# A change to a kernel

A Trainium2 kernel in raw Bass. Each change is traced through the code before it is run; then its result is given, and at the end why.

## The inputs

The reference program's inputs, by name, type and shape:

~~~text
x: float32 [8, 64, 512]
ctx_1024: float32 [8, 1601, 512]
L0_xattn_Wq: float32 [512, 512]
L0_xattn_bq: float32 [512]
L0_xattn_Wk: float32 [512, 512]
L0_xattn_bk: float32 [512]
L0_xattn_Wv: float32 [512, 512]
L0_xattn_bv: float32 [512]
L0_attn_Wq: float32 [512, 512]
L0_attn_Wk: float32 [512, 512]
L0_attn_Wv: float32 [512, 512]
L0_attn_gq: float32 [32]
L0_attn_gk: float32 [32]
L0_attn_Wo: float32 [512, 512]
L0_attn_bo: float32 [512]
L0_attn_ln_w: float32 [512]
L0_attn_ln_b: float32 [512]
L0_ffn_gate_w: float32 [8, 512]
L0_ffn_w_gate: float32 [8, 256, 512]
L0_ffn_w_up: float32 [8, 256, 512]
L0_ffn_w_down: float32 [8, 512, 256]
~~~

## The kernel

This version passes the check below. Parts that the changes do not touch are left out, as marked.

~~~python
from contextlib import ExitStack
import concourse.bass as bass
from concourse import mybir
B, S, D = 8, 64, 512
KEYS = 1601
P = 128
DC = D // P
PAIRS = B // 2
FULL = KEYS // P
TAIL = KEYS - FULL * P
KT = FULL + 1
GT = 2
GROUPS = -(-KT // GT)
CHUNKS = [(0, 4), (4, 8), (8, FULL), (FULL, KT)]
NCH = len(CHUNKS)
HEADS, HD = 16, 32
HPC = P // HD
THRESH, SHARP = 0.29514, 15.0
EPS = 1e-5
NORM_EPS = 1e-12
E, I = 8, 256
IC = I // P
SLOTS = P
EROWS = 512
MAXR = -(-EROWS // SLOTS)
OWN = 2
NVEC = 4
ROWV = 2 * D + 2 * HD
STEPS = ("sum", "on", "y", "norm", "a2", "v", "q", "graw", "k", "kT", "turn", "align0", "align1", "gT", "col", "o", "hnorm", "h", "route", "rank")
BY_SCORES = {0: ("sum",), 1: ("on",), 2: ("y",), 3: ("norm",), 4: ("a2",), 5: ("v",), 6: ("q", "graw", "k"), 7: ("kT",), 8: ("turn",),
             10: ("align0", "align1"), 12: ("gT",), 13: ("col",)}
BY_MAX = ("o",)
BY_SUMS = {1: ("hnorm", "h"), 2: ("route",), 3: ("rank",)}
LAST_SCORES = {0: ("sum",), 1: ("on",), 2: ("y",), 3: ("norm",), 5: ("a2",), 6: ("v",), 8: ("q", "graw")}
LAST_MAX = ("k",)
LAST_SUMS = {0: ("kT",), 2: ("turn",)}
_B, _L = PAIRS - 2, PAIRS - 1
ENDING = ((_L, "sum"), (_B, "align0"), (_B, "align1"), (_L, "on"), (_B, "gT"), (_B, "col"), (_L, "y"), (_L, "norm"), (_B, "o"),
# ... lines 39 to 41 left out
MAX_AT = {5: 0, 9: 1, 13: 2}
MOVES = KT + NCH // 2
AFTER = dict(zip(STEPS, STEPS[1:] + ("end",)))
LINKS = {"sum": 1, "y": 2, "q": 1, "k": 1, "o": 2, "route": 5, "rank": 2}
LINK_AT = {}
ATT_LINKS = 0
# ... lines 48 to 50 left out
LINK_AT["end"] = ATT_LINKS
SOFT_LINKS = NCH + 2
COUNT_LINKS = 3
ROUND_LINKS = 3 + E
def program(nc, A):
    f32, f16, i32 = mybir.dt.float32, mybir.dt.float16, mybir.dt.int32
    ALU, ACT, AX = mybir.AluOpType, mybir.ActivationFunctionType, mybir.AxisListType
    scale = float(D) ** -0.5
    ctx = ExitStack()
    with ctx:
        def sb(name, shape, dt=f32):
            return ctx.enter_context(nc.sbuf_tensor(name + "_sb", shape, dt))
        def sem(name):
            return ctx.enter_context(nc.semaphore(name))
        CTX = sb("CTX", [P, 2 * KT * D])
        ctxb = CTX[:, :].rearrange("p (k t d) -> p k t d", k=2, t=KT)
        CT = sb("CT", [P, 2 * 2 * DC * GT * P])
        ctxT = CT[:, :].rearrange("p (a k c n) -> p a k c n", a=2, k=2, c=DC)
        iotaS = CT[:, 0:E * SLOTS]
        PR = sb("PR", [P, KEYS + KT * P])
        prow = PR[:, 0:KEYS]
        probs = PR[:, KEYS:KEYS + KT * P].rearrange("p (t q) -> p t q", t=KT)
        pick = PR[:, 0:PAIRS * E * SLOTS // 2].bitcast(f16).rearrange("p (a n) -> p a n", a=PAIRS)
        QK = sb("QK", [P, DC * B * S])
        qk = QK[:, :].rearrange("p (c n) -> p c n", c=DC)
# ... lines 76 to 78 left out
        WV = sb("WV", [P, DC * D])
        wv = WV[:, :].rearrange("p (c n) -> p c n", c=DC)
        AW = sb("AW", [P, 3 * DC * D])
        awq, awk, awv = (AW[:, i * DC * D:(i + 1) * DC * D].rearrange("p (c n) -> p c n", c=DC) for i in range(3))
        AO = sb("AO", [P, DC * D])
        awo = AO[:, :].rearrange("p (c n) -> p c n", c=DC)
        WQK = sb("WQK", [P, 2 * DC * D])
        wq = WQK[:, 0:DC * D].rearrange("p (c n) -> p c n", c=DC)
# ... lines 87 to 89 left out
        XW = DC * 2 * I + IC * D
        FF = sb("FF", [P, OWN * XW])
        xall = AW[:, 0:PAIRS * D].rearrange("p (a d) -> p a d", a=PAIRS)
        xn = AW[:, PAIRS * D:2 * PAIRS * D].rearrange("p (a d) -> p a d", a=PAIRS)
        xnT = AW[:, 2 * PAIRS * D:3 * PAIRS * D].rearrange("p (c n) -> p c n", c=DC)
        qpT = AO[:, :].rearrange("p (c n) -> p c n", c=DC)
# ... lines 96 to 102 left out
        def tile(name):
            return sb(name, [P, D])
        qcur = sb("qcur", [P, DC, P])
# ... lines 106 to 117 left out
        vec = sb("vec", [P, NVEC, DC])
# ... lines 119 to 121 left out
        before = sb("before", [P, P], f16)
        ones16 = sb("ones16", [P, P], f16)
        token = sb("token", [P, PAIRS], f16)
# ... lines 125 to 130 left out
        call = sb("call", [P, PAIRS])
        ccur = sb("ccur", [P, 1])
# ... lines 133 to 142 left out
        onehot = sb("onehot", [P, E], f16)
        onesum = sb("onesum", [P, E], f16)
        slot = sb("slot", [P, PAIRS])
        cnt = sb("cnt", [P, 16])
# ... lines 147 to 149 left out
        tok = sb("tok", [SLOTS, 3, E])
        idxg = sb("idxg", [SLOTS, E], i32)
        idxs = sb("idxs", [SLOTS, E], i32)
        def bank(name, n=1):
            return ctx.enter_context(nc.psum_tensor(name, [P, n * 512], f32))
        TR = [bank("TR0"), bank("TR1")]
        SC = bank("SC", 3)
        ST = bank("ST")
        AB = [bank("A0"), bank("A1")]
        def is_last(p):
            return isinstance(p, int) and p == PAIRS - 1
        def places_of(p):
            if is_last(p):
                return x1_l, vs_l, rawT_l, normT_l, XR_l, TR[0], TR[1]
            return x1_own, vs_own, rawT_own, normT_own, XR_own, AB[0], AB[1]
        def gate_up(e):
            return AB[e % 2][:, 0:2 * IC * SLOTS].rearrange("p (m n) -> p m n", m=2 * IC)
        chunk_scores = [SC[:, lo * P:hi * P] for lo, hi in CHUNKS[:-1]] + [ST[:, 0:TAIL]]
        down_bank = [SC[:, 0:D], SC[:, D:2 * D]]
        scratch = nc.dram_tensor("rows", (B * S, 2 * D), f32, kind="Internal").ap()
        names = """passed x_in0 x_in1 wq_in wkT_in vec_in rowv_in wv_in aq_in ak_in av_in awo_in gwT_in
            half_made part_made const_made bias_made ln0_eps ln0_pow xn_made xnT_turned xnT_act xnT_dve
            qp_made qp_moved qk_made qk_moved c_made c_moved gmul gred masks_zeroed
            qcur_made turned0 turned1 moved0 moved1 scored shift_made exp_made pv_chunk rsum_made on_made on_turned pvt_made
            x_loaded xbv_made y_made x1_made x1b_made var1 pow1
            a2_made ratio_made a2_turned rawT_made normT_made v_made v_moved q_made q_sq ssq powq qh_made
            k_made k_sq ssk powk k_moved graw_made graw_moved gates_made vp_made q_turned qmask_act qmask_dve
            k_turned kT_made al_made scaled_made res_made resbd_made col_made gq_made gq_turned gqT_made cgT_made
            o_made x2_made var3 pow3 h_made h_turned hT_made lg_made top_made en_made hot_made
            xr_made xr_free rank_made sum_hot slot_made iota_made count_made rounds_made
            pick_made tok_made idx_made x_turned xT_moved gu_made gate_made act_made y2_made yout_made
            pro_chain soft_chain att_chain round_chain""".split()
        s = {n: sem(n) for n in names}
        s_ctx = [[sem(f"ctx_in{k}{c}") for c in range(NCH)] for k in range(2)]
# ... lines 184 to 187 left out
        def earlier(eng, name, n):
            if not isinstance(n, int) or n > 0:
                eng.wait_ge(s[name], n)
        def earlier_last(eng, name, n):
            if isinstance(n, int) and n > 0:
                eng.wait_ge(s[name], n)
        def settle(eng):
            eng.sem_inc(s["passed"], 1)
        def turned_bank(bank):
            return bank[:, :].rearrange("p (c n) -> p c n", c=DC)
        def move_keys(eng, copy, p, k, t):
            if t >= KT:
                return
            grp, w = t // GT, P if t < FULL else TAIL
            eng.wait_ge(s[f"turned{k}"], MOVES * p + t + 1)
            earlier(eng, "scored", GROUPS * p + (grp - 1 if grp else 0))
            copy(ctxT[:, grp % 2, k, :, (t % GT) * P:(t % GT) * P + w], turned_bank(TR[k])[:, :, 0:w]).then_inc(s[f"moved{k}"], 1)
        def move_numerators(eng, copy, p, c):
            lo, hi = CHUNKS[c]
            w = P if c < NCH - 1 else TAIL
            eng.wait_ge(s[f"turned{c % 2}"], MOVES * p + KT + c // 2 + 1)
            copy(probs[0:w, lo:hi, :], TR[c % 2][0:w, 0:(hi - lo) * P].rearrange("p (t q) -> p t q", q=P)).then_inc(s[f"moved{c % 2}"], 1)
        @block.sync
        def _(sp):
            def load_ctx(b, k, c):
                lo, hi = CHUNKS[c]
                if c < NCH - 1:
                    src = A["ctx"][bass.ds(b, 1), 0:FULL * P, :].rearrange("a (p t) d -> p (a t) d", t=FULL)[:, lo:hi, :]
                    sp.dma_start(ctxb[:, k, lo:hi, :], src).then_inc(s_ctx[k][c], 16)
                else:
                    src = A["ctx"][bass.ds(b, 1), FULL * P:KEYS, :].rearrange("a p d -> p (a d)")
                    sp.dma_start(ctxb[0:TAIL, k, FULL, :], src).then_inc(s_ctx[k][c], 16)
            def load_pair(p):
                for c in range(NCH):
                    earlier(sp, "pv_chunk", NCH * (p - 1) + c + 1)
                    for k in range(2):
                        load_ctx(2 * p + k, k, c)
            def load_weight(dst, name, signal):
                sp.dma_start(dst, A[name].rearrange("(c p) n -> p c n", p=P)).then_inc(s[signal], 16)
            def load_expert(e):
                sp.dma_start(wgu[e], A["wgu"][e]).then_inc(s_w[e], 16)
                sp.dma_start(wdn[e], A["wdn"][e]).then_inc(s_w[e], 16)
            def load_x(p):
                earlier(sp, "x1_made", p)
                sp.dma_start(xrow[:, :], A["x"][bass.ds(p * P, P), :]).then_inc(s["x_loaded"], 16)
            def store_rows(p):
                sp.wait_ge(s["xr_made"], p + 1)
                sp.dma_start(scratch[bass.ds(p * P, P), :], places_of(p)[4][:, :]).then_inc(s["xr_free"], 16)
            sp.sem_inc(s["xr_free"], 16)
            for i in range(2):
                sp.dma_start(xall[:, 2 * i:2 * i + 2, :], A["x"][2 * i * P:(2 * i + 2) * P, :].rearrange("(a p) d -> p a d", p=P)).then_inc(s[f"x_in{i}"], 16)
            load_weight(wq, "wq", "wq_in")
            load_weight(wkT, "wkT", "wkT_in")
            load_x(0)
            load_pair(0)
            load_weight(wv, "wv", "wv_in")
            sp.wait_ge(s["qk_made"], DC)
            sp.wait_ge(s["c_made"], 1)
            load_weight(awq, "awq", "aq_in")
            load_weight(awk, "awk", "ak_in")
            load_weight(awv, "awv", "av_in")
            load_weight(awo, "awo", "awo_in")
            load_pair(1)
            for e in range(OWN):
                load_expert(e)
            with sp.Fori(1, PAIRS - 1) as p:
                load_x(p)
                load_pair(p + 1)
                store_rows(p - 1)
            load_x(PAIRS - 1)
            sp.wait_ge(s["pv_chunk"], NCH * PAIRS)
            for e in range(OWN, OWN + 4):
                load_expert(e)
            sp.wait_ge(s["y_made"], PAIRS)
            load_expert(OWN + 4)
            sp.wait_ge(s["col_made"], PAIRS)
            load_expert(E - 1)
            store_rows(PAIRS - 2)
            store_rows(PAIRS - 1)
            sp.wait_ge(s["xr_free"], 16 * PAIRS + 16)
        @block.gpsimd
        def _(pool):
# ... lines 270 to 286 left out
            g.iota(token[:], pattern=[[P, PAIRS]], base=1, channel_multiplier=1,
                   allow_small_or_imprecise_dtypes=True).then_inc(s["const_made"], 1)
            pool.dma_start(vec[:], A["vec"]).then_inc(s["vec_in"], 16)
            pool.dma_start(rowv[:], A["rowv"].partition_broadcast(P)).then_inc(s["rowv_in"], 16)
            pool.dma_start(gwT[:], A["gwT"]).then_inc(s["gwT_in"], 16)
            for i in range(2):
                pool.wait_ge(s["ln0_eps"], i + 1)
                g.tensor_tensor(rstd[:, 2 * i:2 * i + 2], rstd[:, 2 * i:2 * i + 2], nhalf[:, 0:2], ALU.pow).then_inc(s["ln0_pow"], 1)
            def pair_inputs(p):
                pool.wait_ge(s["qk_moved"], DC)
                pool.wait_ge(s["c_moved"], 1)
                earlier(pool, "scored", GROUPS * p)
                earlier(pool, "shift_made", p)
                g.tensor_copy(qcur[:], qk[:, :, bass.ds(p * P, P)]).then_inc(s["qcur_made"], 1)
                g.tensor_copy(ccur[:], call[:, bass.ds(p, 1)]).then_inc(s["qcur_made"], 1)
            def add_bv(p):
                pool.wait_ge(s["x_loaded"], 16 * p + 16)
                g.tensor_tensor(xrow[:], xrow[:], bv, ALU.add).then_inc(s["xbv_made"], 1)
            def attention(p, step):
                x1, vs, rawT, normT, XR, A0, A1 = places_of(p)
                if step == "norm":
                    pool.wait_ge(s["half_made"], 3)
                    pool.wait_ge(s["var1"], 3 * p + 3)
                    g.tensor_tensor(rstd[:, 0:3], rstd[:, 0:3], halves[:], ALU.pow).then_inc(s["pow1"], 1)
                elif step == "a2":
                    pool.wait_ge(s["a2_made"], p + 1)
                    g.tensor_tensor(x1[:, :], x1[:, :], bo, ALU.add).then_inc(s["x1b_made"], 1)
                elif step == "q":
                    pool.wait_ge(s["ssq"], p + 1)
                    g.tensor_tensor(rn[:, 0:HEADS], ss[:, 0:HEADS], nhalf[:, 0:HEADS], ALU.pow).then_inc(s["powq"], 1)
                elif step == "k":
                    pool.wait_ge(s["ssk"], p + 1)
                    g.tensor_tensor(rn[:, HEADS:], ss[:, HEADS:], nhalf[:, HEADS:], ALU.pow).then_inc(s["powk"], 1)
                elif step == "turn":
                    pool.wait_ge(s["gates_made"], p + 1)
                    pool.wait_ge(s["v_moved"], p + 1)
                    v3 = vs[:, :].rearrange("p (h d) -> p h d", h=HEADS)
                    g.tensor_tensor(v3, v3, gates[:, HEADS:].unsqueeze(2).to_broadcast([P, HEADS, HD]), ALU.mult).then_inc(s["vp_made"], 1)
                elif step == "hnorm":
                    pool.wait_ge(s["var3"], p + 1)
                    g.tensor_tensor(rstd[:, 3:4], rstd[:, 3:4], nhalf[:, 0:1], ALU.pow).then_inc(s["pow3"], 1)
                elif step == "rank":
                    pool.wait_ge(s["rank_made"], p + 1)
                    g.tensor_tensor(onesum[:], onesum[:], onehot[:], ALU.add).then_inc(s["sum_hot"], 1)
            pair_inputs(0)
            pool.wait_ge(s["rowv_in"], 16)
            pool.wait_ge(s["aq_in"], 16)
            pool.wait_ge(s["ak_in"], 16)
            for n in range(2 * DC):
# ... lines 336 to 338 left out
                if n >= 2:
                    pool.wait_ge(s["gred"], n - 1)
                g.tensor_tensor((sq, kh)[n % 2][:, :].rearrange("p (h d) -> p h d", h=HEADS), w, gv, ALU.mult).then_inc(s["gmul"], 1)
            pool.wait_ge(s["qk_made"], DC)
            g.memset(WQK[:], 0.0).then_inc(s["masks_zeroed"], 1)
            with pool.Fori(1, PAIRS - 1) as p:
                pair_inputs(p)
                add_bv(p - 1)
                for step in STEPS:
                    attention(p - 1, step)
            pair_inputs(PAIRS - 1)
            add_bv(PAIRS - 2)
            for step in STEPS[:STEPS.index("turn") + 1]:
                attention(PAIRS - 2, step)
            add_bv(PAIRS - 1)
            pool.wait_ge(s["scored"], GROUPS * PAIRS)
            g.iota(iotaS.rearrange("p (e i) -> p e i", e=E), pattern=[[EROWS, E], [1, SLOTS]], base=0, **loose).then_inc(s["iota_made"], 1)
            for p, step in ENDING:
                attention(p, step)
            pool.wait_ge(s["rounds_made"], 1)
            nr = pool.value_load(rounds[0:1, 0:1], min_val=1, max_val=MAXR)
            pool.wait_ge(s["xr_free"], 16 * PAIRS + 16)
            with pool.Fori(0, nr) as r:
                pool.wait_ge(s["idx_made"], 2 * r + 2)
                settle(pool)
                for e in range(E):
                    g.indirect_dma_start(out=got[e], out_offset=None, in_=scratch[:, :],
                                         in_offset=bass.IndirectOffsetOnAxis(ap=idxg[:, e:e + 1], axis=0)).then_inc(s_got[e], 16)
                for e in range(E):
                    pool.wait_ge(s["yout_made"], E * r + e + 1)
                    settle(pool)
                    g.indirect_dma_start(out=A["out"][:, :], out_offset=bass.IndirectOffsetOnAxis(ap=idxs[:, e:e + 1], axis=0),
                                         in_=yout[e % 2][0:SLOTS, :], in_offset=None,
                                         bounds_check=B * S - 1, oob_is_err=False).then_inc(s_stored[e % 2], 16)
                for i in range(2):
                    pool.wait_ge(s_stored[i], 16 * (E // 2) * (r + 1))
                settle(pool)
        @block.scalar
        def _(act):
            a = nc.scalar
            for t in range(0, PAIRS, 2):
                act.wait_ge(s["xnT_turned"], t + 1)
                a.copy(xnT[:, :, t * P:(t + 1) * P], turned_bank(TR[0])).then_inc(s["xnT_act"], 1)
            act.wait_ge(s["vec_in"], 16)
            for m in range(DC):
                act.wait_ge(s["qp_made"], m + 1)
                a.activation(qpT[:, m, :], AB[m % 2][:, :], ACT.Identity, bias=vec[:, 0, m:m + 1]).then_inc(s["qp_moved"], 1)
            for m in range(DC):
                act.wait_ge(s["qk_made"], m + 1)
                a.copy(qk[:, m, :], AB[m % 2][:, :]).then_inc(s["qk_moved"], 1)
            act.wait_ge(s["c_made"], 1)
            a.copy(call[:], ST[:, 0:PAIRS]).then_inc(s["c_moved"], 1)
            def exponentials(p):
                act.wait_ge(s["shift_made"], p + 1)
                earlier(act, "pv_chunk", NCH * p)
                for c, (lo, hi) in enumerate(CHUNKS):
                    keys = slice(lo * P, min(hi * P, KEYS))
                    a.activation(prow[:, keys], chunk_scores[c], ACT.Exp, bias=mx[:, NCH + 2:NCH + 3], scale=scale,
                                 accum_out=esum[:, c:c + 1]).then_inc(s["exp_made"], 1)
            def attention(p, step):
                x1, vs, rawT, normT, XR, A0, A1 = places_of(p)
                if step == "sum":
                    act.wait_ge(s["rsum_made"], p + 1)
                    act.wait_ge(s["pv_chunk"], NCH * (p + 1))
                    a.activation(on[:], ST[:, :], ACT.Identity, scale=esum[:, NCH + 1:NCH + 2]).then_inc(s["on_made"], 1)
                elif step == "on":
                    act.wait_ge(s["on_turned"], p + 1)
                    a.copy(rawT[:, :, :], turned_bank(A1)).then_inc(s["pvt_made"], 1)
                elif step == "a2":
                    act.wait_ge(s["a2_turned"], p + 1)
                    a.copy(rawT[:, :, :], turned_bank(A1)).then_inc(s["rawT_made"], 1)
                elif step == "v":
                    act.wait_ge(s["v_made"], p + 1)
                    act.wait_ge(s["ratio_made"], p + 1)
                    a.activation(vs[:, :], A0[:, :], ACT.Identity, scale=ratio[:, 0:1]).then_inc(s["v_moved"], 1)
                elif step == "q":
                    act.wait_ge(s["q_made"], p + 1)
                    a.activation(sq[:], A1[:, :], ACT.Square).then_inc(s["q_sq"], 1)
                elif step == "k":
                    act.wait_ge(s["k_made"], p + 1)
                    a.copy(kh[:], A0[:, :]).then_inc(s["k_moved"], 1)
                    act.wait_ge(s["ssq"], p + 1)
                    a.activation(sq[:], A0[:, :], ACT.Square).then_inc(s["k_sq"], 1)
                elif step == "graw":
                    act.wait_ge(s["graw_made"], p + 1)
                    a.copy(graw[:], ST[:, 0:2 * HEADS]).then_inc(s["graw_moved"], 1)
                elif step == "kT":
                    act.wait_ge(s["k_turned"], p + 1)
                    a.copy(rawT[:, :, :], turned_bank(A0)).then_inc(s["kT_made"], 1)
                elif step == "turn":
                    act.wait_ge(s["q_turned"], p + 1)
                    for j in range(2):
                        q = slice(HD * j, HD * (j + 1))
                        a.copy(qmask[q, :, j, :], turned_bank(A1)[q, :, :]).then_inc(s["qmask_act"], 1)
                    act.wait_ge(s["gates_made"], p + 1)
                    a.copy(gq[:, :].rearrange("p (h d) -> p h d", h=HEADS),
                           gates[:, 0:HEADS].unsqueeze(2).to_broadcast([P, HEADS, HD])).then_inc(s["gq_made"], 1)
                elif step in ("align0", "align1"):
                    half = int(step[-1])
                    act.wait_ge(s["scaled_made"], 2 * p + half + 1)
                    a.activation(res[:, 2 * half:2 * half + 2, :], res[:, 2 * half:2 * half + 2, :], ACT.Tanh,
                                 scale=SHARP / 2, bias=tbias[:, 0:1]).then_inc(s["res_made"], 1)
                elif step == "gT":
                    act.wait_ge(s["gq_turned"], p + 1)
                    a.copy(gqT, turned_bank(A1)).then_inc(s["gqT_made"], 1)
                elif step == "h":
                    act.wait_ge(s["h_turned"], p + 1)
                    a.copy(normT[:, :, :], turned_bank(A1)).then_inc(s["hT_made"], 1)
                elif step == "route":
                    act.wait_ge(s["top_made"], p + 1)
                    a.activation(sm[:, 2:3], sm[:, 0:1], ACT.Exp, scale=-1.0).then_inc(s["en_made"], 1)
            act.wait_ge(s["bias_made"], 1)
            for t in range(KT):
                move_keys(act, a.copy, 0, 0, t)
            exponentials(0)
            for c in range(0, NCH, 2):
                move_numerators(act, a.copy, 0, c)
            def pair(p, by_scores, by_max, by_sums):
# ... lines 457 to 485 left out
        def _(dve):
            v = nc.vector
            def linker(name, base):
                n = [0]
                def step(ins, settled=False):
                    n[0] += 1
                    ins.then_inc(s[name], 1)
                    dve.wait_ge(s[name], base + n[0])
                    if settled:
                        settle(dve)
                return step, n
# ... lines 497 to 510 left out
                v.tensor_copy(xnT[:, :, t * P:(t + 1) * P], turned_bank(TR[1])).then_inc(s["xnT_dve"], 1)
            def maximum(p, c):
                link, _ = linker("soft_chain", SOFT_LINKS * p + c)
                dve.wait_ge(s["scored"], GROUPS * p + min(CHUNKS[c][1] // GT, GROUPS - 1) + (c == NCH - 1))
                link(v.tensor_reduce(mx[:, c:c + 1], chunk_scores[c], AX.X, ALU.max))
            def shift(p):
                maximum(p, NCH - 1)
                link, n = linker("soft_chain", SOFT_LINKS * p + NCH)
                link(v.tensor_reduce(mx[:, NCH:NCH + 1], mx[:, 0:NCH], AX.X, ALU.max))
                dve.wait_ge(s["qcur_made"], 2 * p + 2)
                link(v.tensor_tensor(mx[:, NCH + 1:NCH + 2], mx[:, NCH:NCH + 1], ccur[:], ALU.add))
                v.tensor_scalar(mx[:, NCH + 2:NCH + 3], mx[:, NCH + 1:NCH + 2], ccur[:, 0:1], -scale, ALU.subtract, ALU.mult).then_inc(s["shift_made"], 1)
                assert n[0] + NCH == SOFT_LINKS
            def heads(x):
                return x[:, :].rearrange("p (h d) -> p h d", h=HEADS)
            links_made = [ATT_LINKS * (PAIRS - 2)]
            def attention(p, step):
                x1, vs, rawT, normT, XR, A0, A1 = places_of(p)
                def start(k):
                    return linker("att_chain", links_made[0] if isinstance(p, int) else ATT_LINKS * p + LINK_AT[k])
                def statistics(link, x, i):
                    link(v.bn_stats(st[:, i, :], x), settled=True)
                    link(v.bn_aggr(mv[:, i, :], st[:, i, :]))
# ... lines 534 to 620 left out
                elif step == "rank":
                    dve.wait_ge(s["rank_made"], p + 1)
                    link(v.tensor_tensor(rt[:, 1, :], A1[:, 0:E], ebase[:], ALU.add))
                    link(v.tensor_tensor(rt[:, 1, :], rt[:, 1, :], onehot[:], ALU.mult))
                    v.tensor_reduce(slot[:, bass.ds(p, 1)], rt[:, 1, :], AX.X, ALU.add).then_inc(s["slot_made"], 1)
                    dve.wait_ge(s["sum_hot"], p + 1)
                assert LINK_AT[step] + n[0] == LINK_AT[AFTER[step]]
                if isinstance(p, int):
                    links_made[0] += n[0]
            def choose(i):
                v.tensor_scalar(pick[:, i, :], iotaS, slot[:, i:i + 1], None, ALU.is_equal).then_inc(s["pick_made"], 1)
            dve.wait_ge(s["const_made"], 8)
            dve.wait_ge(s["vec_in"], 16)
# ... lines 634 to 668 left out
            for p, step in ENDING:
# ... lines 670 to 676 left out
                elif (p, step) == (PAIRS - 1, "hnorm"):
                    dve.wait_ge(s["slot_made"], PAIRS - 1)
                    choose(PAIRS - 2)
            dve.wait_ge(s["slot_made"], PAIRS)
            choose(PAIRS - 1)
            link, n = linker("round_chain", 0)
            dve.wait_ge(s["count_made"], 1)
            link(v.tensor_reduce(cnt[:, 0:1], AB[0][:, 0:E], AX.X, ALU.max))
            link(v.tensor_scalar(cnt[:, 2:2 + MAXR - 1], limits[:], cnt[:, 0:1], None, ALU.is_lt))
            link(v.tensor_reduce(cnt[:, 1:2], cnt[:, 2:2 + MAXR - 1], AX.X, ALU.add))
            v.tensor_scalar(rounds[0:1, 0:1], cnt[0:1, 1:2], 1.0, None, ALU.add).then_inc(s["rounds_made"], 1)
            assert n[0] == COUNT_LINKS
            dve.wait_ge(s["rounds_made"], 1)
            nr = dve.value_load(rounds[0:1, 0:1], min_val=1, max_val=MAXR)
            with dve.Fori(0, nr) as r:
                link, n = linker("round_chain", COUNT_LINKS + ROUND_LINKS * r)
                dve.wait_ge(s["tok_made"], r + 1)
                link(v.tensor_scalar(tok[:, 0, :], ST[0:SLOTS, 0:E], 0.0, 2.0 * B * S, ALU.is_equal, ALU.mult))
                v.tensor_scalar(idxg[:], ST[0:SLOTS, 0:E], -1.0, 0.0, ALU.add, ALU.max).then_inc(s["idx_made"], 1)
                link(v.tensor_scalar(tok[:, 1, :], ST[0:SLOTS, 0:E], -1.0, None, ALU.add))
                v.tensor_tensor(idxs[:], tok[:, 0, :], tok[:, 1, :], ALU.add).then_inc(s["idx_made"], 1)
                dve.wait_ge(s["pick_made"], PAIRS * r + PAIRS)
                link(v.tensor_scalar(slot[:], slot[:], float(-SLOTS), None, ALU.add))
                def move_x(e):
                    dve.wait_ge(s["x_turned"], E * r + e + 1)
                    if e >= 2:
                        dve.wait_ge(s["gu_made"], E * r + e - 1)
                    v.tensor_copy(xsT[:, e % 2, :, :], TR[e % 2][:, 0:DC * SLOTS].rearrange("p (c n) -> p c n", c=DC)).then_inc(s["xT_moved"], 1)
                def finish(e):
                    dve.wait_ge(s["y2_made"], E * r + e + 1)
                    if e >= 2:
                        dve.wait_ge(s_stored[e % 2], 16 * ((E // 2) * r + e // 2))
                    v.tensor_tensor(yout[e % 2][0:SLOTS, :], down_bank[e % 2][0:SLOTS, :], got[e][:, D:], ALU.add).then_inc(s["yout_made"], 1)
# ... lines 710 to 726 left out
        def _(pe):
            t_ = nc.tensor
            pe.wait_ge(s["const_made"], 8)
            def turn_rows(bank, rows, n, w=P):
                for c in range(DC):
                    last = t_.transpose(bank[:, c * w:c * w + n], rows[:, c * P:(c + 1) * P], ident[0:n, 0:n])
                return last
            def project(bank, left, right):
                for c in range(DC):
                    last = t_.matmul(bank[:, :], left[:, c, :], right[:, c, :], start=(c == 0), stop=(c == DC - 1))
                return last
            for t in range(PAIRS):
                pe.wait_ge(s["xn_made"], t + 1)
                earlier(pe, ("xnT_act", "xnT_dve")[t % 2], t // 2)
                turn_rows(TR[t % 2], xn[:, t, :], P).then_inc(s["xnT_turned"], 1)
            pe.wait_ge(s["wq_in"], 16)
            pe.wait_ge(s["xnT_act"], PAIRS // 2)
            pe.wait_ge(s["xnT_dve"], PAIRS // 2)
            for m in range(DC):
                earlier(pe, "qp_moved", m - 1)
                for c in range(DC):
                    last = t_.matmul(AB[m % 2][:, :], wq[:, c, m * P:(m + 1) * P], xnT[:, c, :], start=(c == 0), stop=(c == DC - 1))
                last.then_inc(s["qp_made"], 1)
            pe.wait_ge(s["wkT_in"], 16)
            pe.wait_ge(s["qp_moved"], DC)
            for m in range(DC):
                earlier(pe, "qk_moved", m - 1)
                for c in range(DC):
                    last = t_.matmul(AB[m % 2][:, :], wkT[:, c, m * P:(m + 1) * P], qpT[:, c, :], start=(c == 0), stop=(c == DC - 1))
                last.then_inc(s["qk_made"], 1)
            pe.wait_ge(s["vec_in"], 16)
            for p in range(PAIRS):
                for c in range(DC):
                    last = t_.matmul(ST[:, p:p + 1], qpT[:, c, p * P:(p + 1) * P], vec[:, 1, c:c + 1], start=(c == 0), stop=(c == DC - 1))
            last.then_inc(s["c_made"], 1)
            def turn_keys(p, t):
                if t >= KT:
                    return
                w = P if t < FULL else TAIL
                for k in range(2):
                    for c, (lo, _) in enumerate(CHUNKS):
                        if t == lo:
                            pe.wait_ge(s_ctx[k][c], 16 * p + 16)
                    earlier(pe, f"moved{k}", MOVES * p + t)
                    turn_rows(TR[k], ctxb[0:w, k, t, :], w, P).then_inc(s[f"turned{k}"], 1)
            def score(p, grp, half):
                lo, n = grp * GT, GT * P if grp < GROUPS - 1 else TAIL
                if half == 0:
                    for k in range(2):
                        pe.wait_ge(s[f"moved{k}"], MOVES * p + min(lo + GT, KT))
                    if grp == 0:
                        pe.wait_ge(s["qcur_made"], 2 * p + 2)
                        earlier(pe, "exp_made", NCH * p)
                    if grp == GROUPS - 1:
                        earlier(pe, "graw_moved", p)
                        if isinstance(p, int) and p == 0:
                            pe.wait_ge(s["c_moved"], 1)
                out = SC[:, lo * P:lo * P + n] if grp < GROUPS - 1 else ST[:, 0:n]
                for c in range(2 * half, 2 * half + 2):
                    for k in range(2):
# ... lines 787 to 790 left out
            def turn_numerators(p, c):
                lo, hi = CHUNKS[c]
                pe.wait_ge(s["exp_made"], NCH * p + c + 1)
                pe.wait_ge(s[f"moved{c % 2}"], MOVES * p + KT + c // 2)
                for t in range(lo, hi):
                    w = P if t < FULL else TAIL
                    last = t_.transpose(TR[c % 2][0:w, (t - lo) * P:(t - lo + 1) * P], prow[:, t * P:t * P + w], ident[:, :])
                last.then_inc(s[f"turned{c % 2}"], 1)
            def weigh(p, c):
                lo, hi = CHUNKS[c]
                pe.wait_ge(s[f"moved{c % 2}"], MOVES * p + KT + c // 2 + 1)
                if c == 0:
                    pe.wait_ge(s["exp_made"], NCH * (p + 1))
                for t in range(lo, hi):
                    w = P if t < FULL else TAIL
                    for k in range(2):
                        q = slice(k * S, (k + 1) * S)
                        last = t_.matmul(ST[q, :], probs[0:w, t, q], ctxb[0:w, k, t, :], start=(t == 0), stop=(t == KT - 1))
                last.then_inc(s["pv_chunk"], 1)
            def attention(p, step):
# ... lines 811 to 880 left out
                elif step == "rank":
                    pe.wait_ge(s["hot_made"], p + 1)
                    earlier_last(pe, "sum_hot", p)
                    t_.matmul(A1[:, 0:E], before[:], onehot[:], start=True, stop=False)
                    t_.matmul(A1[:, 0:E], ones16[:], onesum[:], start=False, stop=True).then_inc(s["rank_made"], 1)
            def scores(p, by_scores):
                turn_keys(p, 0)
                turn_keys(p, 1)
                for u in range(2 * GROUPS):
                    for step in by_scores.get(u, ()):
                        attention(p - 1, step)
                    turn_keys(p, GT + u)
                    score(p, u // 2, u % 2)
            def sums(p, by_max, by_sums):
                for step in by_max:
                    attention(p - 1, step)
                turn_numerators(p, 0)
                for c in range(NCH):
                    if c + 1 < NCH:
                        turn_numerators(p, c + 1)
                    for step in by_sums.get(c, ()):
                        attention(p - 1, step)
                    weigh(p, c)
            scores(0, {})
            sums(0, (), {})
            with pe.Fori(1, PAIRS - 1) as p:
                scores(p, BY_SCORES)
                sums(p, BY_MAX, BY_SUMS)
            scores(PAIRS - 1, LAST_SCORES)
            sums(PAIRS - 1, LAST_MAX, LAST_SUMS)
            for p, step in ENDING:
                attention(p, step)
            pe.wait_ge(s["sum_hot"], PAIRS)
            pe.wait_ge(s["slot_made"], PAIRS)
            t_.matmul(AB[0][:, 0:E], ones16[:], onesum[:], start=True, stop=True).then_inc(s["count_made"], 1)
            pe.wait_ge(s["rounds_made"], 1)
            nr = pe.value_load(rounds[0:1, 0:1], min_val=1, max_val=MAXR)
            with pe.Fori(0, nr) as r:
                pe.wait_ge(s["pick_made"], PAIRS * r + PAIRS)
                for e in range(E):
                    for i in range(PAIRS):
                        last = t_.matmul(ST[0:SLOTS, e:e + 1], pick[:, i, e * SLOTS:(e + 1) * SLOTS], token[:, i:i + 1],
                                         start=(i == 0), stop=(i == PAIRS - 1))
                last.then_inc(s["tok_made"], 1)
                def turn_x(e):
                    pe.wait_ge(s_got[e], 16 * r + 16)
                    if e >= 2:
                        pe.wait_ge(s["xT_moved"], E * r + e - 1)
                    turn_rows(TR[e % 2], got[e], SLOTS, SLOTS).then_inc(s["x_turned"], 1)
                def down(e):
                    pe.wait_ge(s["act_made"], E * r + e + 1)
                    if e >= 2:
                        pe.wait_ge(s["yout_made"], E * r + e - 1)
                    for c in range(IC):
                        last = t_.matmul(down_bank[e % 2][0:SLOTS, :], hact[:, e % 2, c, :], wdn[e][:, c, :],
                                         start=(c == 0), stop=(c == IC - 1))
                    last.then_inc(s["y2_made"], 1)
                turn_x(0)
                for e in range(E):
                    if e + 1 < E:
                        turn_x(e + 1)
                    pe.wait_ge(s_w[e], 32)
                    pe.wait_ge(s["xT_moved"], E * r + e + 1)
                    if e >= 2:
                        pe.wait_ge(s["act_made"], E * r + e - 1)
                    for m in range(2 * IC):
                        for c in range(DC):
# ... lines 948 to 953 left out
def kernel(**inputs):
# ... lines 955 to 958 left out
    def column(v):
        return v.reshape(DC, P).T
# ... lines 961 to 975 left out
    A = {k: nc.dram_tensor(k, v.shape, mybir.dt.from_np(v.dtype), kind="ExternalInput").ap() for k, v in arrays.items()}
    A["out"] = nc.dram_tensor("out", (B * S, D), mybir.dt.float32, kind="ExternalOutput").ap()
# ... lines 978 to 981 left out
~~~

## The check

Each version is built for the chip and then run in the instruction-level simulator with its race detector on. The run must end, and the outputs must be finite and agree with the reference within bounds. A version can fail by a data race, a semaphore race, a deadlock, NaN or inf, wrong values, a read of memory that it has not written, or a refusal by the build. The simulator fills memory that was never written with NaN and refuses most reads of bytes that still belong to an earlier tile.

## Change 1, to the kernel above

~~~diff
--- before.py
+++ after.py
@@ -51,7 +51,7 @@
 LINK_AT["end"] = ATT_LINKS
 SOFT_LINKS = NCH + 2
 COUNT_LINKS = 3
-ROUND_LINKS = 3 + E
+ROUND_LINKS = 4 + E
 def program(nc, A):
     f32, f16, i32 = mybir.dt.float32, mybir.dt.float16, mybir.dt.int32
     ALU, ACT, AX = mybir.AluOpType, mybir.ActivationFunctionType, mybir.AxisListType
@@ -170,14 +170,14 @@
         names = """passed x_in0 x_in1 wq_in wkT_in vec_in rowv_in wv_in aq_in ak_in av_in awo_in gwT_in
             half_made part_made const_made bias_made ln0_eps ln0_pow xn_made xnT_turned xnT_act xnT_dve
             qp_made qp_moved qk_made qk_moved c_made c_moved gmul gred masks_zeroed
-            qcur_made turned0 turned1 moved0 moved1 scored shift_made exp_made pv_chunk rsum_made on_made on_turned pvt_made
+            qcur_made ccur_made turned0 turned1 moved0 moved1 scored shift_made exp_made pv_chunk rsum_made on_made on_turned pvt_made
             x_loaded xbv_made y_made x1_made x1b_made var1 pow1
             a2_made ratio_made a2_turned rawT_made normT_made v_made v_moved q_made q_sq ssq powq qh_made
             k_made k_sq ssk powk k_moved graw_made graw_moved gates_made vp_made q_turned qmask_act qmask_dve
             k_turned kT_made al_made scaled_made res_made resbd_made col_made gq_made gq_turned gqT_made cgT_made
             o_made x2_made var3 pow3 h_made h_turned hT_made lg_made top_made en_made hot_made
             xr_made xr_free rank_made sum_hot slot_made iota_made count_made rounds_made
-            pick_made tok_made idx_made x_turned xT_moved gu_made gate_made act_made y2_made yout_made
+            pick_made tok_made idxg_made idxs_made x_turned xT_moved gu_made gate_made act_made y2_made yout_made
             pro_chain soft_chain att_chain round_chain""".split()
         s = {n: sem(n) for n in names}
         s_ctx = [[sem(f"ctx_in{k}{c}") for c in range(NCH)] for k in range(2)]
@@ -241,11 +241,12 @@
             load_x(0)
             load_pair(0)
             load_weight(wv, "wv", "wv_in")
-            sp.wait_ge(s["qk_made"], DC)
-            sp.wait_ge(s["c_made"], 1)
+            sp.wait_ge(s["qp_made"], 2 * DC)
             load_weight(awq, "awq", "aq_in")
             load_weight(awk, "awk", "ak_in")
             load_weight(awv, "awv", "av_in")
+            sp.wait_ge(s["qk_made"], DC)
+            sp.wait_ge(s["c_made"], 1)
             load_weight(awo, "awo", "awo_in")
             load_pair(1)
             for e in range(OWN):
@@ -292,13 +293,14 @@
             for i in range(2):
                 pool.wait_ge(s["ln0_eps"], i + 1)
                 g.tensor_tensor(rstd[:, 2 * i:2 * i + 2], rstd[:, 2 * i:2 * i + 2], nhalf[:, 0:2], ALU.pow).then_inc(s["ln0_pow"], 1)
-            def pair_inputs(p):
+            def pair_queries(p):
                 pool.wait_ge(s["qk_moved"], DC)
+                earlier(pool, "scored", GROUPS * p)
+                g.tensor_copy(qcur[:], qk[:, :, bass.ds(p * P, P)]).then_inc(s["qcur_made"], 1)
+            def pair_bias(p):
                 pool.wait_ge(s["c_moved"], 1)
-                earlier(pool, "scored", GROUPS * p)
                 earlier(pool, "shift_made", p)
-                g.tensor_copy(qcur[:], qk[:, :, bass.ds(p * P, P)]).then_inc(s["qcur_made"], 1)
-                g.tensor_copy(ccur[:], call[:, bass.ds(p, 1)]).then_inc(s["qcur_made"], 1)
+                g.tensor_copy(ccur[:], call[:, bass.ds(p, 1)]).then_inc(s["ccur_made"], 1)
             def add_bv(p):
                 pool.wait_ge(s["x_loaded"], 16 * p + 16)
                 g.tensor_tensor(xrow[:], xrow[:], bv, ALU.add).then_inc(s["xbv_made"], 1)
@@ -328,7 +330,7 @@
                 elif step == "rank":
                     pool.wait_ge(s["rank_made"], p + 1)
                     g.tensor_tensor(onesum[:], onesum[:], onehot[:], ALU.add).then_inc(s["sum_hot"], 1)
-            pair_inputs(0)
+            pair_queries(0)
             pool.wait_ge(s["rowv_in"], 16)
             pool.wait_ge(s["aq_in"], 16)
             pool.wait_ge(s["ak_in"], 16)
@@ -341,12 +343,15 @@
                 g.tensor_tensor((sq, kh)[n % 2][:, :].rearrange("p (h d) -> p h d", h=HEADS), w, gv, ALU.mult).then_inc(s["gmul"], 1)
             pool.wait_ge(s["qk_made"], DC)
             g.memset(WQK[:], 0.0).then_inc(s["masks_zeroed"], 1)
+            pair_bias(0)
             with pool.Fori(1, PAIRS - 1) as p:
-                pair_inputs(p)
+                pair_queries(p)
+                pair_bias(p)
                 add_bv(p - 1)
                 for step in STEPS:
                     attention(p - 1, step)
-            pair_inputs(PAIRS - 1)
+            pair_queries(PAIRS - 1)
+            pair_bias(PAIRS - 1)
             add_bv(PAIRS - 2)
             for step in STEPS[:STEPS.index("turn") + 1]:
                 attention(PAIRS - 2, step)
@@ -359,12 +364,14 @@
             nr = pool.value_load(rounds[0:1, 0:1], min_val=1, max_val=MAXR)
             pool.wait_ge(s["xr_free"], 16 * PAIRS + 16)
             with pool.Fori(0, nr) as r:
-                pool.wait_ge(s["idx_made"], 2 * r + 2)
+                pool.wait_ge(s["idxg_made"], r + 1)
                 settle(pool)
                 for e in range(E):
                     g.indirect_dma_start(out=got[e], out_offset=None, in_=scratch[:, :],
                                          in_offset=bass.IndirectOffsetOnAxis(ap=idxg[:, e:e + 1], axis=0)).then_inc(s_got[e], 16)
                 for e in range(E):
+                    if e == 0:
+                        pool.wait_ge(s["idxs_made"], r + 1)
                     pool.wait_ge(s["yout_made"], E * r + e + 1)
                     settle(pool)
                     g.indirect_dma_start(out=A["out"][:, :], out_offset=bass.IndirectOffsetOnAxis(ap=idxs[:, e:e + 1], axis=0),
@@ -376,18 +383,17 @@
         @block.scalar
         def _(act):
             a = nc.scalar
-            for t in range(0, PAIRS, 2):
-                act.wait_ge(s["xnT_turned"], t + 1)
-                a.copy(xnT[:, :, t * P:(t + 1) * P], turned_bank(TR[0])).then_inc(s["xnT_act"], 1)
             act.wait_ge(s["vec_in"], 16)
-            for m in range(DC):
-                act.wait_ge(s["qp_made"], m + 1)
-                a.activation(qpT[:, m, :], AB[m % 2][:, :], ACT.Identity, bias=vec[:, 0, m:m + 1]).then_inc(s["qp_moved"], 1)
+            for half in range(2):
+                act.wait_ge(s["xnT_turned"], 2 * half + 1)
+                a.copy(xnT[:, :, 2 * P * half:2 * P * half + P], turned_bank(TR[0])).then_inc(s["xnT_act"], 1)
+                for m in range(DC):
+                    act.wait_ge(s["qp_made"], DC * half + m + 1)
+                    a.activation(qpT[:, m, 2 * P * half:2 * P * (half + 1)], AB[m % 2][:, 0:2 * P], ACT.Identity,
+                                 bias=vec[:, 0, m:m + 1]).then_inc(s["qp_moved"], 1)
             for m in range(DC):
                 act.wait_ge(s["qk_made"], m + 1)
                 a.copy(qk[:, m, :], AB[m % 2][:, :]).then_inc(s["qk_moved"], 1)
-            act.wait_ge(s["c_made"], 1)
-            a.copy(call[:], ST[:, 0:PAIRS]).then_inc(s["c_moved"], 1)
             def exponentials(p):
                 act.wait_ge(s["shift_made"], p + 1)
                 earlier(act, "pv_chunk", NCH * p)
@@ -450,6 +456,8 @@
             act.wait_ge(s["bias_made"], 1)
             for t in range(KT):
                 move_keys(act, a.copy, 0, 0, t)
+            act.wait_ge(s["c_made"], 1)
+            a.copy(call[:], AB[0][:, 0:PAIRS]).then_inc(s["c_moved"], 1)
             exponentials(0)
             for c in range(0, NCH, 2):
                 move_numerators(act, a.copy, 0, c)
@@ -517,7 +525,7 @@
                 maximum(p, NCH - 1)
                 link, n = linker("soft_chain", SOFT_LINKS * p + NCH)
                 link(v.tensor_reduce(mx[:, NCH:NCH + 1], mx[:, 0:NCH], AX.X, ALU.max))
-                dve.wait_ge(s["qcur_made"], 2 * p + 2)
+                dve.wait_ge(s["ccur_made"], p + 1)
                 link(v.tensor_tensor(mx[:, NCH + 1:NCH + 2], mx[:, NCH:NCH + 1], ccur[:], ALU.add))
                 v.tensor_scalar(mx[:, NCH + 2:NCH + 3], mx[:, NCH + 1:NCH + 2], ccur[:, 0:1], -scale, ALU.subtract, ALU.mult).then_inc(s["shift_made"], 1)
                 assert n[0] + NCH == SOFT_LINKS
@@ -681,7 +689,7 @@
             choose(PAIRS - 1)
             link, n = linker("round_chain", 0)
             dve.wait_ge(s["count_made"], 1)
-            link(v.tensor_reduce(cnt[:, 0:1], AB[0][:, 0:E], AX.X, ALU.max))
+            link(v.tensor_reduce(cnt[:, 0:1], TR[1][:, E:2 * E], AX.X, ALU.max))
             link(v.tensor_scalar(cnt[:, 2:2 + MAXR - 1], limits[:], cnt[:, 0:1], None, ALU.is_lt))
             link(v.tensor_reduce(cnt[:, 1:2], cnt[:, 2:2 + MAXR - 1], AX.X, ALU.add))
             v.tensor_scalar(rounds[0:1, 0:1], cnt[0:1, 1:2], 1.0, None, ALU.add).then_inc(s["rounds_made"], 1)
@@ -691,10 +699,11 @@
             with dve.Fori(0, nr) as r:
                 link, n = linker("round_chain", COUNT_LINKS + ROUND_LINKS * r)
                 dve.wait_ge(s["tok_made"], r + 1)
-                link(v.tensor_scalar(tok[:, 0, :], ST[0:SLOTS, 0:E], 0.0, 2.0 * B * S, ALU.is_equal, ALU.mult))
-                v.tensor_scalar(idxg[:], ST[0:SLOTS, 0:E], -1.0, 0.0, ALU.add, ALU.max).then_inc(s["idx_made"], 1)
-                link(v.tensor_scalar(tok[:, 1, :], ST[0:SLOTS, 0:E], -1.0, None, ALU.add))
-                v.tensor_tensor(idxs[:], tok[:, 0, :], tok[:, 1, :], ALU.add).then_inc(s["idx_made"], 1)
+                link(v.tensor_reduce(tok[:, 2, :], ST[0:SLOTS, 0:PAIRS * E].rearrange("p (i e) -> p e i", i=PAIRS), AX.X, ALU.add))
+                v.tensor_scalar(idxg[:], tok[:, 2, :], -1.0, 0.0, ALU.add, ALU.max).then_inc(s["idxg_made"], 1)
+                link(v.tensor_scalar(tok[:, 0, :], tok[:, 2, :], 0.0, 2.0 * B * S, ALU.is_equal, ALU.mult))
+                link(v.tensor_scalar(tok[:, 1, :], tok[:, 2, :], -1.0, None, ALU.add))
+                v.tensor_tensor(idxs[:], tok[:, 0, :], tok[:, 1, :], ALU.add).then_inc(s["idxs_made"], 1)
                 dve.wait_ge(s["pick_made"], PAIRS * r + PAIRS)
                 link(v.tensor_scalar(slot[:], slot[:], float(-SLOTS), None, ALU.add))
                 def move_x(e):
@@ -735,30 +744,29 @@
                 for c in range(DC):
                     last = t_.matmul(bank[:, :], left[:, c, :], right[:, c, :], start=(c == 0), stop=(c == DC - 1))
                 return last
-            for t in range(PAIRS):
+            def turn_x0(t):
                 pe.wait_ge(s["xn_made"], t + 1)
                 earlier(pe, ("xnT_act", "xnT_dve")[t % 2], t // 2)
                 turn_rows(TR[t % 2], xn[:, t, :], P).then_inc(s["xnT_turned"], 1)
             pe.wait_ge(s["wq_in"], 16)
-            pe.wait_ge(s["xnT_act"], PAIRS // 2)
-            pe.wait_ge(s["xnT_dve"], PAIRS // 2)
-            for m in range(DC):
-                earlier(pe, "qp_moved", m - 1)
-                for c in range(DC):
-                    last = t_.matmul(AB[m % 2][:, :], wq[:, c, m * P:(m + 1) * P], xnT[:, c, :], start=(c == 0), stop=(c == DC - 1))
-                last.then_inc(s["qp_made"], 1)
+            for half in range(2):
+                for u in range(2):
+                    turn_x0(2 * half + u)
+                pe.wait_ge(s["xnT_act"], half + 1)
+                pe.wait_ge(s["xnT_dve"], half + 1)
+                for m in range(DC):
+                    earlier(pe, "qp_moved", DC * half + m - 1)
+                    for c in range(DC):
+                        last = t_.matmul(AB[m % 2][:, 0:2 * P], wq[:, c, m * P:(m + 1) * P], xnT[:, c, 2 * P * half:2 * P * (half + 1)],
+                                         start=(c == 0), stop=(c == DC - 1))
+                    last.then_inc(s["qp_made"], 1)
             pe.wait_ge(s["wkT_in"], 16)
-            pe.wait_ge(s["qp_moved"], DC)
+            pe.wait_ge(s["qp_moved"], 2 * DC)
             for m in range(DC):
                 earlier(pe, "qk_moved", m - 1)
                 for c in range(DC):
                     last = t_.matmul(AB[m % 2][:, :], wkT[:, c, m * P:(m + 1) * P], qpT[:, c, :], start=(c == 0), stop=(c == DC - 1))
                 last.then_inc(s["qk_made"], 1)
-            pe.wait_ge(s["vec_in"], 16)
-            for p in range(PAIRS):
-                for c in range(DC):
-                    last = t_.matmul(ST[:, p:p + 1], qpT[:, c, p * P:(p + 1) * P], vec[:, 1, c:c + 1], start=(c == 0), stop=(c == DC - 1))
-            last.then_inc(s["c_made"], 1)
             def turn_keys(p, t):
                 if t >= KT:
                     return
@@ -775,12 +783,10 @@
                     for k in range(2):
                         pe.wait_ge(s[f"moved{k}"], MOVES * p + min(lo + GT, KT))
                     if grp == 0:
-                        pe.wait_ge(s["qcur_made"], 2 * p + 2)
+                        pe.wait_ge(s["qcur_made"], p + 1)
                         earlier(pe, "exp_made", NCH * p)
                     if grp == GROUPS - 1:
                         earlier(pe, "graw_moved", p)
-                        if isinstance(p, int) and p == 0:
-                            pe.wait_ge(s["c_moved"], 1)
                 out = SC[:, lo * P:lo * P + n] if grp < GROUPS - 1 else ST[:, 0:n]
                 for c in range(2 * half, 2 * half + 2):
                     for k in range(2):
@@ -883,6 +889,9 @@
                     earlier_last(pe, "sum_hot", p)
                     t_.matmul(A1[:, 0:E], before[:], onehot[:], start=True, stop=False)
                     t_.matmul(A1[:, 0:E], ones16[:], onesum[:], start=False, stop=True).then_inc(s["rank_made"], 1)
+                    if is_last(p):
+                        t_.matmul(A1[:, E:2 * E], ones16[:], onesum[:], start=True, stop=False)
+                        t_.matmul(A1[:, E:2 * E], ones16[:], onehot[:], start=False, stop=True).then_inc(s["count_made"], 1)
             def scores(p, by_scores):
                 turn_keys(p, 0)
                 turn_keys(p, 1)
@@ -902,26 +911,33 @@
                         attention(p - 1, step)
                     weigh(p, c)
             scores(0, {})
+            pe.wait_ge(s["vec_in"], 16)
+            for p in range(PAIRS):
+                for c in range(DC):
+                    last = t_.matmul(AB[0][:, p:p + 1], qpT[:, c, p * P:(p + 1) * P], vec[:, 1, c:c + 1], start=(c == 0), stop=(c == DC - 1))
+            last.then_inc(s["c_made"], 1)
             sums(0, (), {})
             with pe.Fori(1, PAIRS - 1) as p:
                 scores(p, BY_SCORES)
                 sums(p, BY_MAX, BY_SUMS)
             scores(PAIRS - 1, LAST_SCORES)
             sums(PAIRS - 1, LAST_MAX, LAST_SUMS)
+            def find_tokens(r, i):
+                pe.wait_ge(s["pick_made"], PAIRS * r + i + 1)
+                for e in range(E):
+                    last = t_.matmul(ST[0:SLOTS, i * E + e:i * E + e + 1], pick[:, i, e * SLOTS:(e + 1) * SLOTS], token[:, i:i + 1],
+                                     start=True, stop=True)
+                if i == PAIRS - 1:
+                    last.then_inc(s["tok_made"], 1)
             for p, step in ENDING:
                 attention(p, step)
-            pe.wait_ge(s["sum_hot"], PAIRS)
-            pe.wait_ge(s["slot_made"], PAIRS)
-            t_.matmul(AB[0][:, 0:E], ones16[:], onesum[:], start=True, stop=True).then_inc(s["count_made"], 1)
+                if (p, step) == (PAIRS - 1, "route"):
+                    for i in range(PAIRS - 1):
+                        find_tokens(0, i)
+            find_tokens(0, PAIRS - 1)
             pe.wait_ge(s["rounds_made"], 1)
             nr = pe.value_load(rounds[0:1, 0:1], min_val=1, max_val=MAXR)
             with pe.Fori(0, nr) as r:
-                pe.wait_ge(s["pick_made"], PAIRS * r + PAIRS)
-                for e in range(E):
-                    for i in range(PAIRS):
-                        last = t_.matmul(ST[0:SLOTS, e:e + 1], pick[:, i, e * SLOTS:(e + 1) * SLOTS], token[:, i:i + 1],
-                                         start=(i == 0), stop=(i == PAIRS - 1))
-                last.then_inc(s["tok_made"], 1)
                 def turn_x(e):
                     pe.wait_ge(s_got[e], 16 * r + 16)
                     if e >= 2:
@@ -939,6 +955,10 @@
                 for e in range(E):
                     if e + 1 < E:
                         turn_x(e + 1)
+                    if e >= E - PAIRS:
+                        if e == E - PAIRS:
+                            pe.wait_ge(s["idxs_made"], r + 1)
+                        find_tokens(r + 1, e - (E - PAIRS))
                     pe.wait_ge(s_w[e], 32)
                     pe.wait_ge(s["xT_moved"], E * r + e + 1)
                     if e >= 2:
~~~

### Trace

1. The diff, hunk by hunk.
   - `ROUND_LINKS` goes from 3+E to 4+E.
   - `ccur_made` is new, and `idx_made` splits into `idxg_made` and `idxs_made`.
   - Sync: the awq/awk/awv loads wait for `qp_made` 2*DC, and awo waits for `qk_made` and `c_made`.
   - GpSimd: `pair_inputs` splits into `pair_queries` and `pair_bias`, with `pair_bias(0)` after the memset of `WQK`. The two index waits are split.
   - ScalarE: xnT/qpT run in halves, and the `call` copy moves after the key moves and reads `AB[0]`.
   - VectorE: `shift` waits `ccur_made`, the count reads `TR[1][:, E:2 * E]`, and token rows are reduced from ST.
   - TensorE: half projections, c matmuls in `AB[0]` after `scores(0)`, two count matmuls in step "rank" of the last pair, and `find_tokens` issued early and again inside the rounds.

2. Half projections. PE turns x tiles 0 and 1, waits `xnT_act` 1 and `xnT_dve` 1, then makes four matmul groups into `AB[m % 2][:, 0:2 * P]`. In half 1, m=0 waits `qp_moved` 4-1=3, which covers the copy of m=2 out of `AB[0]`. m=1 waits 4, covering `AB[1]`. m=3 waits 6, covering m=1 of this half. The qk stage waits `qp_moved` 8, which also frees both banks. Turn t=2 waits `xnT_act` 1 before it overwrites `TR[0]`. ScalarE produces `xnT_act` 1 before it first waits on `qp_made`, so there is no cycle. Nothing fails here.

3. Weight loads. `AW` holds `xall`, `xn` and `xnT`. `qp_made` 8 follows every PE read of `xnT`, and those matmuls follow the transposes of `xn`. Each `xn` tile is announced by `xn_made`, which the transposes wait for, so the loads cannot overtake its writer either. `AO` holds `qpT`, which is read by the qk matmuls and the c matmuls. awo waits for both `qk_made` 4 and `c_made` 1, which closes that overlap.

4. Can moving c create a cycle? `c_made` comes after `scores(0)`, which needs pair 0's context, `qcur_made` 1 and the key moves. The sync queue has issued pair 0 and aq/ak/av before it waits for `c_made`. GpSimd reaches `pair_bias(0)` only after the `gmul` loop, whose n=7 needs `gred` 6. The place of `gred` against `shift(0)` on VectorE is in left-out lines, so this point stays open.

5. Bank `AB[0]` for c. `qcur_made` needs `qk_moved` 4, so the old readers are finished. Later PE users of `AB[0]` come after `sums(0)`, where `turn_numerators` waits `exp_made`. That needs `shift_made`, then `ccur_made`, then `c_moved`, so the copy of `call` has landed by then.

6. Round links. In a round, VectorE links the ST reduce, `tok` 0, `tok` 1 and `slot`, which makes 4, against 3 before. The remaining E are in lines left out and untouched, so 4+E agrees with the printed change. `tok[:, 2, :]` exists because `tok` is `[SLOTS, 3, E]`. The reduce input is `[SLOTS, E, PAIRS]`, all 32 columns of which are written by `find_tokens`.

7. `find_tokens`. Each column has its own `start=True, stop=True` matmul, so clearing written-bits loses no sum. In the rounds, e=4 waits `idxs_made` r+1 and only then rewrites ST. Round r's only reader of ST is the linked reduce, which is complete before `idxs_made`. For i=0..2 before the rounds, `pick_made` 3 comes from `choose(PAIRS - 2)` at "hnorm" of the last pair, ahead of "route" in the shared order, so PE can be satisfied there. ST's users in the left-out PE steps cannot be read.

8. Step "rank" of the last pair. The printed PE lines are:
   `t_.matmul(A1[:, 0:E], ones16[:], onesum[:], start=False, stop=True).then_inc(s["rank_made"], 1)`
   then `t_.matmul(A1[:, E:2 * E], ones16[:], onesum[:], start=True, stop=False)`
   then the `onehot` matmul with `count_made`.
   With PAIRS=4, `rank_made` becomes 4 when the second matmul completes, and the two count matmuls follow with no wait between. Who is released at 4?

9. GpSimd at step "rank": `pool.wait_ge(s["rank_made"], p + 1)` then `g.tensor_tensor(onesum[:], onesum[:], onehot[:], ALU.add)`. With p=3 it waits 4 and then writes `onesum`. The third matmul reads `onesum` as its moving operand and carries no increment before that write. Is there another order? `sum_hot` orders the write before later readers, but nothing makes GpSimd wait for `count_made`. The old code read `onesum` for the count only after `pe.wait_ge(s["sum_hot"], PAIRS)`. That wait is removed, and the sum is now formed from the old `onesum` plus `onehot`. If GpSimd writes first, `onehot` is counted twice. This is an unordered write against a read in SBUF.

10. Does GpSimd really run this step for p=3? Part of `ENDING` is left out, but GpSimd walks it with `attention(p, step)`, and VectorE's "rank" branch waits `sum_hot` p+1. The passing code also needed `sum_hot` 4 on PE. So the write exists, and the suspicion stands.

11. The same release affects PSUM. For the last pair, A1 is `TR[1]`. VectorE, at `rank_made` 4, issues `v.tensor_tensor(rt[:, 1, :], A1[:, 0:E], ...)`, reading bank `TR[1]` in all quadrants. The count matmuls write columns 8..15 of that bank, and nothing separates the two. The Trainium skill, on its PSUM page, says a TensorE write and a VectorE read of one bank and quadrant at once collide even at disjoint columns. This is a second unordered pair in the same place. The first group's bits being cleared by `start=True` does no harm, as that group is closed.

12. The index split. The gather waits `idxg_made` r+1, and the scatter waits `idxs_made` r+1 before its first store. VectorE rewrites these indices only for the next round, whose `tok_made` depends on `find_tokens` late in the present round; the remaining guards sit in left-out lines. No certain fault shows here.

13. Weighing. The certain fault is that `rank_made` is raised before the count matmuls, which still read `onesum` and still write `TR[1]`, while GpSimd and VectorE are released by it. It holds on every schedule, because no wait joins these accesses. The hidden place of `gred` leaves a possible hang as a lesser risk, and wrong counts would only follow from the race. The forecast is that the race detector stops this version at the last pair's "rank" step, on `onesum` or on bank `TR[1]`.

Verdict before the run: it fails with a data race (chance of passing: 5 in 100).

### Result

The version failed with a data race.

~~~text
RaceCondition: Single-core race (core 0)
WRITE(onesum_sb) without proper synchronization with prior op READ(onesum_sb) which is PE instruction #1213, but this WRITE is only synchronized with PE instructions through #1212.
Prior Instruction I-2965 :  PE Matmult out=[dt.float32@TR1_set+8:[[512, 128], [1, 8]]] in=[dt.float16@onesum_sb_set:[[8, 128], [1, 8]], dt.float16@ones16_sb_set:[[128, 128], [1, 128]]] start_tensor_calc=True stop_tensor_calc=False tile_size=(128, 128) tile_position=(0, 0) 
Current Instruction I-341 :  PL TensorTensor wait:S[rank_made]>=4 out=[dt.float16@onesum_sb_set:[[8, 128], [1, 8]]] in=[dt.float16@onesum_sb_set:[[8, 128], [1, 8]], dt.float16@onehot_sb_set:[[8, 128], [1, 8]]] op=AluOpType.add  update:S[sum_hot]++1
~~~

## Trying a fix

Step 9 found this fault: I-2965, PE instruction #1213, is the count matmul into TR1 at +8 that reads `onesum`; I-341 writes `onesum` at `rank_made` 4, which covers PE only through #1212. Step 11's bank pair shares it, so `rank_made` must follow both count matmuls.

~~~diff
--- before.py
+++ after.py
@@ -888,9 +888,9 @@
                     pe.wait_ge(s["hot_made"], p + 1)
                     earlier_last(pe, "sum_hot", p)
-                    t_.matmul(A1[:, 0:E], before[:], onehot[:], start=True, stop=False)
-                    t_.matmul(A1[:, 0:E], ones16[:], onesum[:], start=False, stop=True).then_inc(s["rank_made"], 1)
                     if is_last(p):
                         t_.matmul(A1[:, E:2 * E], ones16[:], onesum[:], start=True, stop=False)
                         t_.matmul(A1[:, E:2 * E], ones16[:], onehot[:], start=False, stop=True).then_inc(s["count_made"], 1)
+                    t_.matmul(A1[:, 0:E], before[:], onehot[:], start=True, stop=False)
+                    t_.matmul(A1[:, 0:E], ones16[:], onesum[:], start=False, stop=True).then_inc(s["rank_made"], 1)
             def scores(p, by_scores):
                 turn_keys(p, 0)
~~~

Matmuls complete in order, so `rank_made` 4 now follows every read of `onesum` and every write to `TR[1]` in this step. The rank group's `start=True` clears written-bits but keeps the finished counts, and no increment is added or lost. The remaining risk lies in the rounds, where `find_tokens(r + 1, ...)` waits for `pick_made` from left-out VectorE lines; a hang there could have been hidden by the race. Chance of passing: 84 in 100.

The patched version passed the check.

The run confirms that, with the count group first, `rank_made` releases GpSimd and VectorE only after both count matmuls; the hang that the forecast feared from left-out lines did not show. It was not run on a chip. The patch cures the fault and keeps the early count. It gives up the overlap of the last pair's count matmuls with the work that `rank_made` releases. Waits for `count_made` on both engines would be another place.

## Why change 1 failed

An increment covers the matmul that carries it and those before it on PE, not later ones; that rule decides the case, and the message bears it out.

In the passing kernel the count read `onesum` after `pe.wait_ge(s["sum_hot"], PAIRS)`, so the GpSimd write came first, and it wrote `AB[0]` only after `slot_made`. The change removed both waits.

On a chip (not run) the `onesum` overlap can count `onehot` twice, which likely only adds rounds. The failing version also writes `TR[1]` while VectorE, released by the same increment, may read `A1[:, 0:E]` there. The Trainium skill's PSUM page says such an overlap raises `PSUM_COLLISION`, disjoint columns included, and mostly gives wrong read data.

The trace in hindsight. The forecast was right. Step 9 decided it, and the message names exactly its pair. Step 11's second fault, the shared bank `TR[1]`, is not in the message; the patched version orders that pair too, since one increment now follows both groups. No run showed the bank pair alone. Steps 4, 7 and 12 leaned on left-out lines: the place of `gred`, the users of ST and the remaining index guards. The patched version leaves those lines alone and passes, which settles these points for the simulator's run.

To carry over. When matmuls are added after the one that carries an increment, list every engine that the increment releases and check what each writes in SBUF, and what each reads or writes in the PSUM bank, against the added matmuls. When a read is moved ahead of a removed wait, check which write that wait had kept away from it.
